# A change to a kernel

A Trainium2 kernel in raw Bass. Each change is traced through the code before it is run; then its result is given, and at the end why.

## The inputs

From the reference program:

~~~python
kernel_name = 'mk_flamingo_gated_d1_seqx_r4_3bbf6c'
~~~

The reference program's inputs, by name, type and shape:

~~~text
x: float32 [16, 256, 256]
ctx_1024: float32 [16, 256, 256]
g_xattn: float32 [1]
g_ffn: float32 [1]
L0_xattn_Wq: float32 [256, 256]
L0_xattn_bq: float32 [256]
L0_xattn_Wk: float32 [256, 256]
L0_xattn_bk: float32 [256]
L0_xattn_Wv: float32 [256, 256]
L0_xattn_bv: float32 [256]
L0_xattn_Wo: float32 [256, 256]
L0_xattn_bo: float32 [256]
L0_ffn_w_router: float32 [256, 8]
L0_ffn_w1: float32 [8, 256, 512]
L0_ffn_w3: float32 [8, 256, 512]
L0_ffn_w2: float32 [8, 512, 256]
L0_ffn_ws1: float32 [256, 512]
L0_ffn_ws3: float32 [256, 512]
L0_ffn_ws2: float32 [512, 256]
~~~

## The kernel

This version passes the check below. Parts that the changes do not touch are left out, as marked.

~~~python
from contextlib import ExitStack
import numpy as np
import concourse.bass as bass
from concourse import mybir
F32 = mybir.dt.float32
F32R = mybir.dt.float32r
I32 = mybir.dt.int32
U32 = mybir.dt.uint32
ALU = mybir.AluOpType
ACT = mybir.ActivationFunctionType
AX = mybir.AxisListType.X
P = 128
NB, L, E = 16, 256, 256
H, D = 16, 16
NX, HID = 8, 512
TC = L // P
EC = E // P
FC = HID // P
NTOK = NB * L
R = 3
RV = 4
RX = 7
RC = 2
# ... lines 24 to 29 stand in the diff
MROW = ROWS - 1
WP = 3
X2_PARTS = 4
# ... lines 33 to 53 left out
C_ID, C_UP, C_ONE, C_MROW = 0, P, 2 * P, 3 * P
# ... lines 55 to 82 left out
def moved(e, sem, value):
    if isinstance(value, int) and value <= 0:
        return
    e.wait_ge(sem, value)
class Batch:
    def __init__(self, b):
        self.b = b
        self.slot = b % R
        self.turn = b // R
        self.v_slot = b % RV
        self.x_slot = b % RX
        self.c_slot = b % RC
    def n(self, per=1, k=0):
        return self.b * per + k
def build(nc, x, ctxT, gates, wT, bqk, bv, bo, wr, wall, cst, out):
    with ExitStack() as keep:
        def sem(name):
            return keep.enter_context(nc.semaphore(name))
        def sb(stack, name, shape, dt=F32):
            return stack.enter_context(nc.sbuf_tensor(name, shape, dt))
# ... lines 103 to 107 left out
        K = sb(keep, "consts", [P, CW])
        ident = K[:, C_ID:C_ID + P]
# ... lines 110 to 122 left out
        with ExitStack() as a:
# ... lines 124 to 126 left out
            bv_s = sb(a, "bv_s", [P, EC, P])
# ... lines 128 to 134 left out
            q4 = [sb(a, f"q4_{i}", [P, H // 2, L], F32R) for i in range(R)]
# ... lines 136 to 142 left out
            mx = [sb(a, f"row_max_{i}", [P, TC, H]) for i in range(R)]
            mT = sb(a, "minus_max_T", [H, L], F32R)
            wo_h = sb(a, "wo_h", [P, EC, E], F32R)
            wo_l = sb(a, "wo_l", [P, EC, E], F32R)
            gbo = sb(a, "gated_bo", [P, E])
# ... lines 148 to 152 left out
            wt_raw = pT[:, 0:4, :]
# ... lines 154 to 156 left out
            oT_h = sb(a, "oT_h", [P, EC, L], F32R)
# ... lines 158 to 171 left out
            slot = sb(a, "slot_f", [P, TC, 2])
# ... lines 173 to 208 left out
        SS = keep.enter_context(nc.psum_tensor("bank_ss", [P, 1024], F32))
        SM = keep.enter_context(nc.psum_tensor("bank_sm", [P, 1024], F32))
        bank = [SS[:, 0:512], SS[:, 512:1024], SM[:, 0:512], SM[:, 512:1024]]
        bank += [keep.enter_context(nc.psum_tensor(f"bank{i}", [P, 512], F32)) for i in range(4, 8)]
        T2, T0, T1 = bank[5], bank[6], bank[7]
        OT = [bank[4][:, 0:L], bank[4][:, L:2 * L]]
        V_RAMP, Q_RAMP = bank[4], T1
# ... lines 216 to 221 stand in the diff
        x_in = [sem(f"x_in{i}") for i in range(2)]; c_in = sem("c_in")
        var1_ok = sem("var1_ok"); rstd1_ok = sem("rstd1_ok"); var2_ok = sem("var2_ok"); rstd2_ok = sem("rstd2_ok")
        xn_ok = sem("xn_ok"); xc_ok = sem("xc_ok"); xnT_ps = sem("xnT_ps"); xnTh_ok = sem("xnTh_ok"); xnTl_ok = sem("xnTl_ok")
        ch_ok = sem("ch_ok"); cl_ok = sem("cl_ok")
        q_ps = sem("q_ps"); qH_ok = sem("q_high_ok"); qh_ok = sem("qh_ok"); ql_ok = sem("ql_ok")
        k_ps = sem("k_ps"); kH_ok = sem("k_high_ok"); kh_ok = sem("kh_ok"); kl_ok = sem("kl_ok")
        v_ps = sem("v_ps"); vr_ok = sem("vr_ok");
        high_st = [sem(f"{side}_high_st") for side in "qk"]; low_st = [sem(f"{side}_low_st") for side in "qk"]; stk = [sem(f"stk{i}") for i in range(R)]
        sm_ps = sem("sm_ps"); mx_ok = sem("mx_ok"); mT_ps = sem("mT_ps"); mT_ok = sem("mT_ok")
        mrow = sem("mrow")
        ss_ps = sem("ss_ps"); exp_ok = sem("exp_ok"); pv_ps = sem("pv_ps"); ot_ok = sem("ot_ok")
        oq_ps = sem("oq_ps"); o_ok = sem("o_ok"); oT_ps = sem("oT_ps"); oTh_ok = sem("oTh_ok")
        oTl_ok = sem("oTl_ok"); op_ps = sem("op_ps"); xb_ok = sem("xb_ok")
        x2_ok = sem("x2_ok"); xn2_ok = sem("xn2_ok"); x2_st = sem("x2_st"); xT_st = sem("xT_st")
        xn2T_ps = sem("xn2T_ps"); xn2T_ok = sem("xn2T_ok"); lg_ps = sem("lg_ps"); lgc_ok = sem("lgc_ok"); pos_ok = sem("pos_ok"); lgd_ok = sem("lgd_ok")
# ... lines 237 to 243 stand in the diff
        gh_ok = sem("gh_ok"); gl_ok = sem("gl_ok"); w2_ps = sem("w2_ps"); last_up = sem("last_up"); last_sg = sem("last_sg"); last_g = sem("last_g"); last_gh = sem("last_gh"); last_gl = sem("last_gl"); last_w2 = sem("last_w2"); last_mix = sem("last_mix"); last_st = sem("last_st")
        y_ok = sem("y_ok"); y_st = sem("y_st"); to_in = sem("to_in"); go_ok = sem("go_ok"); tok_ok = sem("tok_ok"); x2_in = sem("x2_in")
        yg_in = [sem(f"yg_in{i}") for i in range(NB)]
        spare_ok = sem("spare_ok"); mix_ok = sem("mix_ok"); o_st = [sem(f"o_st{i}") for i in range(2)]
# ... lines 248 to 251 left out
        def among_first(batch, n):
            return batch.b < n
        def exp_bank(b, pv):
            return SM if b == NB - 1 and pv % 2 or b == NB - 2 and pv == PAIRS - 1 else SS
        def q_bank(A):
            return Q_RAMP if among_first(A, R) else T2
        def max_bank(b, p):
            return SS if b == 0 and p % 2 else SM
        def late_pair(C, S, p):
            return (S, PAIRS - LATE + p) if p < LATE else (C, p - LATE)
        def parts(rows_d, first, n):
            return rows_d[bass.ds(first, n), :].rearrange("(t p) d -> p t d", p=P)
        def clear_behind(e, lists, done):
            for k in lists:
                z = e.value_load(tab[0:1, T_Z + k:T_Z + k + 1], min_val=0, max_val=NX * REG - 2 * TR)
                e.dma_start(xs_d[bass.ds(z, 2 * TR), :].rearrange("(t p) d -> p t d", p=P),
                            zero[:, :].unsqueeze(1).to_broadcast([P, 2 * TS, XW])).then_inc(done, 16)
# ... lines 269 to 276 left out
        def _(sp):
# ... lines 278 to 287 left out
            def load_weights(w):
                sp.dma_start(wt_raw[:, w, :], wT[w].rearrange("p c n -> p (c n)")).then_inc(wt_in[w], 16)
            load_x(Batch(0))
            load_c(Batch(0))
# ... lines 292 to 296 left out
            load_x(Batch(1))
            load_weights(3)
            sp.dma_start(gt[:, :], gates).then_inc(few_in, 16)
            sp.dma_start(bv_s[:, :, :], bv).then_inc(few_in, 16)
            sp.dma_start(gbo[:, :], bo).then_inc(few_in, 16)
            sp.dma_start(wr_s[:, :, :], wr).then_inc(few_in, 16)
            def half_out(A, side):
                for high, done, st in ((0, (qH_ok, kH_ok)[side], high_st[side]), (2, (ql_ok, kl_ok)[side], low_st[side])):
                    moved(sp, st, A.n(16))
                    sp.wait_ge(done, A.n(1, 1))
                    c8 = 4 * side + high
                    sp.dma_start(qk_d[A.slot, c8:c8 + 2].rearrange("c p t -> p c t"), qk_s[:, c8:c8 + 2, :].bitcast(F32)).then_inc(st, 16)
            def terms_in(F, side):
                if among_first(F, R):
                    sp.wait_ge((q_zero, k_init)[side][F.b], 1)
                for st, terms, c8 in ((high_st[side], ((1, 2), (0, 1))[side], 4 * side), (low_st[side], ((0,), (2,))[side], 4 * side + 2)):
                    sp.wait_ge(st, F.n(16, 16))
                    rows = qk_d[F.slot, c8:c8 + 2].rearrange("c p t -> (c p) t").rearrange("(s j) t -> j s t", j=2 * D)
                    for term in terms:
# ... lines 316 to 325 stand in the diff
                    max_rows(C)
                if Eb and Eb.b > R:
                    load_c(Eb)
                if S3:
                    store_turned(S3)
                if F and not among_first(F, R):
                    sp.wait_ge(ss_ps, F.n(PAIRS, -(R - 1) * PAIRS))
                    terms_in(F, 1)
                    terms_in(F, 0)
                if A:
                    half_out(A, 1)
# ... lines 337 to 340 left out
                if A:
                    half_out(A, 0)
# ... lines 343 to 360 left out
            b0, b1, b2 = (Batch(k) for k in range(R))
            load_c(b1)
            load_x(b2)
            half_out(b0, 1)
            terms_in(b0, 1)
# ... lines 366 to 382 stand in the diff
            store_turned(Batch(NB - 3))
            load_shared(2)
            store_x2(Batch(NB - 2))
            store_turned(Batch(NB - 2))
            load_shared(3)
            store_x2(Batch(NB - 1))
            load_shared(4)
            store_turned(Batch(NB - 1))
            load_shared(5)
            sp.wait_ge(ends_ok, 1)
            clear_behind(sp, (0,), z_first)
            sp.wait_ge(sc_done[0], NB * 32)
# ... lines 395 to 407 stand in the diff
                r = tile_row(u)
                sp.wait_ge(xt_ok, u + EARLY)
                load_tile(r)
            def load_rows(u):
                r = tile_row(u)
                moved(sp, y_st, u * 32)
                sp.dma_start(to[:, :].unsqueeze(2), parts(xs_d, r, TR)[:, :, E:XW].bitcast(I32), allow_slow_non_contiguous=True).then_inc(to_in, 16)
            load_routed(2)
            load_shared(EARLY)
            load_shared(EARLY + 1)
# ... lines 418 to 424 stand in the diff
            for j in range(3):
                load_rows(last3 + j)
            def store_out(b):
# ... lines 428 to 443 left out
        def _(pe):
# ... lines 445 to 452 left out
            def weights(batch, w):
                if among_first(batch, 1):
# ... lines 455 to 476 left out
                                         w_l[p][:, W2O + k * E:W2O + (k + 1) * E]), FC)
                r.then_inc(w2_ps, 1)
            def keep_warm(at, n):
                for k in range(n):
# ... lines 481 to 487 stand in the diff
                        own = slice(ROWS * par, ROWS * par + ROWS)
                        r = pe.matmul(exp_bank(V.b, pv)[:, par * 512 + half * L:par * 512 + (half + 1) * L],
                                      k4[V.slot][own, pv, half * P:(half + 1) * P], q4[V.slot][own, pv, :],
                                      start=True, stop=True)
                r.then_inc(ss_ps, 1)
# ... lines 493 to 499 stand in the diff
                        r = pe.matmul(max_bank(B.b, p)[:, par * 512 + half * L:par * 512 + (half + 1) * L],
                                      q4[B.slot][own, p, half * P:(half + 1) * P], k4[B.slot][own, p, :],
                                      start=True, stop=True)
                r.then_inc(sm_ps, 1)
            def values(V, g):
                if g == 0:
                    if among_first(V, RV):
                        pe.wait_ge(v_init, V.b + 1)
                    pe.wait_ge(vr_ok, max(R, V.n(1, 1)))
                pe.wait_ge(exp_ok, V.n(PAIRS, 2 * g + 2))
                moved(pe, ot_ok, V.n(4, g))
                for kc in range(TC):
                    for i in range(4):
                        h = 4 * g + i
                        r = pe.matmul(OT[g % 2][PVW * i:PVW * (i + 1), :], v_s[V.v_slot][:, kc, h, :],
                                      pT[:, h % 8, kc * L:(kc + 1) * L], start=kc == 0, stop=kc == TC - 1)
                r.then_inc(pv_ps, 1)
            def transposes(bnk, src, done):
                for ic in range(EC):
                    for t in range(TC):
                        r = pe.transpose(bnk[:, ic * L + t * P:ic * L + (t + 1) * P],
                                         src[:, t, ic * P:(ic + 1) * P], ident)
                r.then_inc(done, 1)
            def attention_rows(S):
                pe.wait_ge(ot_ok, S.n(4, 4))
                for qc in range(TC):
                    for g in range(4):
                        r = pe.transpose((T0, T1)[qc][:, g * P:(g + 1) * P], oT_s[S.b % 2][:, g, qc * P:(qc + 1) * P], ident)
                    r.then_inc(oq_ps, 1)
            def project(bnk, w, oc, src_h, src_l, done):
                three(bnk[:, oc * L:(oc + 1) * L],
# ... lines 531 to 536 left out
            def turn_max(C, S2):
                pe.wait_ge(mx_ok, C.n(PAIRS, PAIRS))
                if S2:
                    pe.wait_ge(oTl_ok, S2.n(1, 1))
                else:
                    moved(pe, xnTl_ok, min(NB, C.n(1, 3)))
# ... lines 543 to 548 stand in the diff
            def project_out(S2):
                weights(S2, 3)
                pe.wait_ge(oTl_ok, S2.n(1, 1))
                for t in range(TC):
                    project_rows(T1, t, oT_h, oT_l, wo_h, wo_l, op_ps)
            def turn_norm(S2):
                pe.wait_ge(xn2_ok, S2.n(1, 1))
                pe.wait_ge(x2_ok, S2.n(1, 1))
                transposes(T1, xn2_s[S2.slot][:, :, 0:E], xn2T_ps)
            def logits(S3, at):
                if among_first(S3, 1):
# ... lines 560 to 566 left out
            def rank(S3, at):
                pe.wait_ge(oh_ok, S3.n(1, 1))
                moved(pe, acc_ok, S3.n())
                if among_first(S3, 1):
# ... lines 571 to 575 left out
            def one(i):
                A, B, C, S, S2, S3 = (stage(i, k) for k in (3, 1, 0, -1, -2, -3))
                for p in range(PAIRS):
                    V, pv = late_pair(C, S, p)
# ... lines 580 to 590 stand in the diff
                        values(S, 2)
                    if p == 1 and S3:
                        logits(S3, lg_p)
                    if p == 1 and A:
                        pe.wait_ge(cl_ok, A.n(1, 1))
                        if among_first(A, R):
# ... lines 597 to 601 left out
                            project(T2, 1, oc, c_h[A.c_slot], c_l[A.c_slot], k_ps)
                    if p == 2 and S:
                        values(S, 3)
# ... lines 605 to 619 stand in the diff
                        moved(pe, vr_ok, A.n())
                        for t in range(TC):
                            project_rows(V_RAMP, t, c_h[A.c_slot], c_l[A.c_slot], wt_h[:, 2], wt_l[:, 2], v_ps)
# ... lines 623 to 632 left out
                    if p == 4 and C:
                        values(C, 0)
                    if p == 5 and S:
                        if A:
                            pe.wait_ge(xnTl_ok, A.n(1, 1))
                        elif S2:
                            pe.wait_ge(oTl_ok, S2.n(1, 1))
                        if S2:
                            pe.wait_ge(x2_ok, S2.n(1, 1))
# ... lines 642 to 648 stand in the diff
                        if among_first(A, R):
                            moved(pe, qh_ok, A.n())
                        else:
# ... lines 652 to 657 left out
                    if p == 6 and C:
                        values(C, 1)
                    if p == 6 and S:
                        turn_out(S)
                    if p == 7 and A and not among_first(A, R):
# ... lines 663 to 682 stand in the diff
            scores_to_exp(x15, PAIRS - 1)
            values(x15, 2)
            logits(x13, lg_tail)
            project_out(x14)
            values(x15, 3)
            pe.wait_ge(w_ok, WP)
            pe.wait_ge(exp_ok, NB * PAIRS)
# ... lines 690 to 692 left out
            pe.wait_ge(x2_ok, x14.n(1, 1))
# ... lines 694 to 696 left out
            turn_norm(x14)
            up1(1, SHARED)
            logits(x14, lg_tail)
            project_out(x15)
            rank(x14, rk_tail)
# ... lines 702 to 704 left out
            pe.wait_ge(lgc_ok, x14.n(1, 1))
# ... lines 706 to 712 left out
            for g in range(3, EARLY):
                up1(g, SHARED)
                if g == 3:
                    pe.wait_ge(acc_ok, NB)
                    pe.matmul(T0[:, 0:NX], counters[:, 1, :], acc[:, 0, :], start=True, stop=True).then_inc(cnt_ps, 1)
# ... lines 718 to 732 left out
            pe.wait_ge(tab_ok, 1)
# ... lines 734 to 765 left out
        def _(act):
            act.sem_inc(y_ok, 1)
            def high_weights(w):
                act.wait_ge(wt_in[w], 16)
                act.activation(wt_h[:, w, :, :] if w < 3 else wo_h[:, :, :], wt_raw[:, w, :].rearrange("p (c n) -> p c n", c=EC), ACT.Copy).then_inc(wth_ok, 1)
            def high_context(Eb):
                act.wait_ge(c_in, Eb.n(16, 16))
                moved(act, v_ps, Eb.n(2, -2 * (RC - 1)))
                act.activation(c_h[Eb.c_slot][:, :, :], c_s[:, :, :], ACT.Copy).then_inc(ch_ok, 1)
            def clear_k(i):
                act.activation(k4[i][:, :, :], K[:, C_MROW:C_MROW + 1].unsqueeze(2).to_broadcast([P, H // 2, L]), ACT.Copy).then_inc(k_init[i], 1)
            def clear_q(i):
                act.activation(q4[i][:, :, :], zero[:, 0:1].unsqueeze(2).to_broadcast([P, H // 2, L]), ACT.Copy).then_inc(q_zero[i], 1)
            act.wait_ge(zero_ok, 1)
            high_context(Batch(0))
            for w in W_ORDER:
                high_weights(w)
            def probs(V, pv):
                if pv == 0 and among_first(V, 1):
                    act.wait_ge(wtl_ok, 4)
                    act.wait_ge(bo_ps, 1)
                act.wait_ge(ss_ps, V.n(PAIRS, pv + 1))
                moved(act, pv_ps, V.n(4, pv // 2 - 1))
                act.activation(pT[:, 2 * (pv % 4):2 * (pv % 4) + 2, :].rearrange("p h t -> p (h t)"),
                               exp_bank(V.b, pv)[:, :], ACT.Exp, scale=D ** -0.5).then_inc(exp_ok, 1)
            def head_out(V, g):
                if V:
                    act.wait_ge(pv_ps, V.n(4, g + 1))
                    moved(act, oq_ps, V.n(2, -2))
                    act.activation(oT_s[V.b % 2][:, g, :], OT[g % 2], ACT.Copy).then_inc(ot_ok, 1)
            def from_bank(dst, bnk, ps, b, used, count, done):
# ... lines 797 to 802 stand in the diff
                moved(act, xT_st, S3.n(16))
                from_bank(xn2T, T1, xn2T_ps, S3, lg_ps, S3.n(), xn2T_ok)
            def router_exp(S3):
                act.wait_ge(lgd_ok, S3.n(1, 1))
                act.activation(ex[S3.slot][:, :, :], lgd[S3.slot][:, :, :], ACT.Exp).then_inc(ex_ok, 1)
            def one(i):
                Eb, A, F, C, S, S3 = (stage(i, k) for k in (4, 3, 2, 0, -1, -3))
                def q_or_k(side, bnk, ps, half):
                    if half == 0:
# ... lines 812 to 815 left out
                        moved(act, (ql_ok, kl_ok)[side], A.n())
                    else:
                        moved(act, low_st[side], A.n(16))
                    for oc in range(EC):
                        dst = qk_s[:, 4 * side + 2 * half + oc, :]
                        r = act.activation(dst.bitcast(F32) if half else dst, bnk[:, oc * L:(oc + 1) * L], ACT.Identity,
                                           bias=bqk_s[:, 2 * side + oc:2 * side + oc + 1])
                    r.then_inc(((qH_ok, qh_ok), (kH_ok, kh_ok))[side][half], 1)
                def before(p):
                    if p == 0 and F:
                        act.wait_ge(v_ps, F.n(2, 2))
# ... lines 827 to 836 stand in the diff
                        q_or_k(1, T2, k_ps, 0)
                    if p == 3:
                        head_out(S, 3)
                    if p == (2 if A and A.b == 0 else 3) and A:
                        from_bank(xnT_h, T0, xnT_ps, A, q_ps, A.n(2), xnTh_ok)
                    if p == 5:
                        head_out(C, 0)
                    if p == 6 and A:
                        q_or_k(0, q_bank(A), q_ps, 0)
                    if p == 7:
                        head_out(C, 1)
                    if p == 7 and S:
                        out_high(S)
                def behind(p):
# ... lines 851 to 863 left out
                    if i == SPLIT_AT and p in (1, 3, 5):
                        n = p // 2
                        act.wait_ge(w_in[n], 16)
                        act.activation(w_h0[:, part(n)], wraw[:, part(n)], ACT.Copy).then_inc(w_used, 1)
                    if i == NB - 1 and p == 1:
                        x_high_shared(0, 0)
                for p in range(PAIRS):
                    before(p)
                    V, pv = late_pair(C, S, p)
# ... lines 873 to 880 left out
                if A and among_first(A, 1):
                    act.wait_ge(few_in, 64)
                    act.activation(gate[:, :], gt[:, :], ACT.Tanh).then_inc(gate_ok, 1)
                    act.activation(counters[:, :, :].rearrange("p n q -> p (n q)"), K[:, C_UP:C_UP + 2 * P], ACT.Copy).then_inc(count_ok, 1)
            def x_high_shared(j, g):
                act.wait_ge(xs_in[j % 2], 16 * (j // 2) + 16)
                moved(act, h3_ps, g)
                act.activation(xg_h[:, :, :], xsT[j % 2][:, :, :], ACT.Copy).then_inc(xh_ok, 1)
            def x_high_routed(g):
                act.wait_ge(xt_ok, g + 1)
                act.wait_ge(h3_ps, g)
                act.activation(xg_h[:, :, :], psX[:, :].rearrange("p (c t) -> p c t", c=EC), ACT.Copy).then_inc(xh_ok, 1)
# ... lines 893 to 898 left out
            def g_high(g):
                act.wait_ge(g_ok, g + 1)
                moved(act, w2_ps, g)
                act.activation(gT_h[:, :, :], gg[:, :, :], ACT.Copy).then_inc(gh_ok, 1)
            def y_early(g):
                act.wait_ge(w2_ps, g + 1)
                act.activation(ysh[:, g, :], psY[:, :], ACT.Copy).then_inc(y_ok, 1)
            def y_before(g, sent):
                act.wait_ge(w2_ps, g)
                moved(act, y_st, sent * 32)
                act.activation(y_s[:, :, :].rearrange("p t d -> p (t d)"), psY[:, :], ACT.Copy).then_inc(y_ok, 1)
            iterations(act, one)
            x13, x14, x15 = (Batch(NB - k) for k in (3, 2, 1))
# ... lines 912 to 944 left out
            act.wait_ge(tab_ok, 1)
# ... lines 946 to 969 left out
            for n in range(2):
# ... lines 971 to 973 left out
                act.activation(fin_h[:, 2 * n:2 * n + 2, :], gg[:, 2 * n:2 * n + 2, :], ACT.Copy).then_inc(last_gh, 1)
        @block.vector
        def _(v):
# ... lines 977 to 984 left out
            def link(ins):
                mark(ins)
                settle()
            link(v.memset(zero[:, :], 0.0))
            link(v.tensor_copy(acc[:, :, :].rearrange("p t e -> p (t e)"), zero[:, 0:TC * NX]))
            v.tensor_copy(spare_v[:, :], acc[:, 0, 0:1].bitcast(F32)).then_inc(zero_ok, 1)
            def clear_q(i):
                v.tensor_copy(q4[i][:, :, :], zero[:, 0:1].unsqueeze(2).to_broadcast([P, H // 2, L])).then_inc(q_zero[i], 1)
            def clear_k(i):
                v.tensor_copy(k4[i][:, :, :], K[:, C_MROW:C_MROW + 1].unsqueeze(2).to_broadcast([P, H // 2, L])).then_inc(k_init[i], 1)
# ... lines 995 to 997 left out
            def weights_low(first, count):
                for n, w in list(enumerate(W_ORDER))[first:first + count]:
                    v.wait_ge(wth_ok, n + 1)
                    rest, high = (wt_l[:, w], wt_h[:, w]) if w < 3 else (wo_l[:, :, :], wo_h[:, :, :])
                    v.tensor_tensor(rest, wt_raw[:, w, :].rearrange("p (c n) -> p c n", c=EC), high.bitcast(F32), ALU.subtract).then_inc(wtl_ok, 1)
            def scale_gates():
                v.wait_ge(gate_ok, 1)
                link(v.tensor_scalar(gsc[:, 0:1], gate[:, 1:2], 1.0 / 3.0, None, ALU.mult))
                link(v.tensor_scalar(gsc[:, 1:2], gate[:, 1:2], 2.0 / 3.0, None, ALU.mult))
# ... lines 1007 to 1013 stand in the diff
            v.wait_ge(zero_ok, 1)
            clear_q(0)
# ... lines 1016 to 1027 left out
            def add_eps(mv, done):
                settle()
                v.tensor_scalar(mv[:, :, 1], mv[:, :, 1], 1e-5, None, ALU.add).then_inc(done, 1)
# ... lines 1031 to 1038 stand in the diff
                for t in range(TC):
                    r = v.max(m8[:, t, :], at[:, t * NX:(t + 1) * NX])
                link(r)
# ... lines 1042 to 1044 left out
                moved(v, ex_ok, S3.n(1, 1 - R))
                v.tensor_tensor(lgd[S3.slot][:, :, :], m8[:, :, :], m8[:, :, 0:1].to_broadcast([P, TC, NX]), ALU.subtract).then_inc(lgd_ok, 1)
            def masks(S3):
                v.wait_ge(lgc_ok, S3.n(1, 1))
                link(v.tensor_tensor(oh[:, :, :, :],
                                     K[:, C_TI:C_TI + NX].unsqueeze(1).unsqueeze(1).to_broadcast([P, TC, 2, NX]),
                                     top[:, :, 0:2].unsqueeze(3).to_broadcast([P, TC, 2, NX]), ALU.is_equal))
                link(v.tensor_tensor(msk[:, :, :], oh[:, :, 0, :], oh[:, :, 1, :], ALU.add))
                v.tensor_tensor(acc[:, 1, :], acc[:, 0, :].bitcast(F32), msk[:, 0, :].bitcast(F32), ALU.add).then_inc(oh_ok, 1)
            def positions(S3, at):
                v.wait_ge(rk_ps, S3.n(1, 1))
                v.tensor_tensor(pos[:, :, :], at.rearrange("p (t e) -> p t e", t=TC),
                                K[:, C_EB:C_EB + NX].unsqueeze(1).to_broadcast([P, TC, NX]), ALU.add).then_inc(pos_ok, 1)
            def list_slots(S3):
                v.wait_ge(pos_ok, S3.n(1, 1))
                link(v.tensor_tensor(pr[:, :, :, :], oh[:, :, :, :], pos[:, :, :].unsqueeze(2).to_broadcast([P, TC, 2, NX]), ALU.mult))
                link(v.tensor_reduce(slot[:, :, :], pr[:, :, :, :], AX, ALU.add))
                moved(v, sc_done[1], S3.n(32, -32))
                v.tensor_copy(slot_i[S3.b % 2][:, :, :], slot[:, :, :]).then_inc(slot_ok, 1)
                v.tensor_tensor(acc[:, 0, :], acc[:, 1, :].bitcast(F32), msk[:, 1, :].bitcast(F32), ALU.add).then_inc(acc_ok, 1)
            def score_sum(S3):
                v.wait_ge(ex_ok, S3.n(1, 1))
                link(v.tensor_reduce(ssum[:, :], ex[S3.slot][:, :, :], AX, ALU.add))
# ... lines 1068 to 1072 left out
            def residual(S2):
# ... lines 1074 to 1076 left out
                v.scalar_tensor_tensor(x2_s[:, :, :], T1[:, :].rearrange("p (t d) -> p t d", t=TC), gate[:, 0:1],
                                       x_s[S2.x_slot][:, :, :], ALU.mult, ALU.add).then_inc(x2_ok, 1)
# ... lines 1079 to 1081 left out
            def residual_variance(S2):
                mean_and_variance(bst2, bmv2)
                add_eps(bmv2, var2_ok)
            def norm(S2):
                v.wait_ge(rstd2_ok, S2.n(1, 1))
                moved(v, sc_done[1], S2.n(32, 32 - R * 32))
                for t in range(TC):
                    r = v.tensor_scalar(xn2_s[S2.slot][:, t, 0:E], x2_s[:, t, :], bmv2[:, t, 0:1], rstd2[:, t:t + 1], ALU.subtract, ALU.mult)
                r.then_inc(xn2_ok, 1)
# ... lines 1091 to 1101 left out
            def out_low(S):
                v.wait_ge(oTh_ok, S.n(1, 1))
                low(oT_l[:, :, :], bank_chunks(T0), oT_h[:, :, :]).then_inc(oTl_ok, 1)
            def one(i):
                Eb, A, B, S, S2, S3, S4 = (stage(i, k) for k in (4, 3, 1, -1, -2, -3, -4))
# ... lines 1107 to 1127 left out
                def behind(p):
# ... lines 1129 to 1139 left out
                    if p == 3 and A:
                        v.wait_ge(xnTh_ok, A.n(1, 1))
                        low(xnT_l[:, :, :], bank_chunks(T0), xnT_h[:, :, :]).then_inc(xnTl_ok, 1)
# ... lines 1143 to 1158 left out
                for p in range(PAIRS):
                    before(p)
                    if B:
                        row_max(B, p)
# ... lines 1163 to 1169 left out
                if A and among_first(A, R - 1):
                    clear_v(A.b + 1)
                if A and A.b == 0:
                    scale_gates()
# ... lines 1174 to 1180 stand in the diff
                low(xg_l[:, :, :], xsT[j % 2][:, :, :], xg_h[:, :, :]).then_inc(xl_ok, 1)
            def turn_rows(g):
                v.wait_ge(xg_in, g * 64 + 64)
# ... lines 1184 to 1200 left out
            iterations(v, one)
            x13, x14, x15 = (Batch(NB - k) for k in (3, 2, 1))
            best_two(x13, lg_tail)
# ... lines 1204 to 1214 stand in the diff
            best_two(x14, lg_tail)
            masks(x14)
            g_low(0)
            residual(x15)
            residual_stats(x15)
            residual_variance(x15)
            positions(x14, rk_tail)
            x_low_shared(2, 2)
            list_slots(x14)
            norm(x15)
# ... lines 1225 to 1233 left out
            v.wait_ge(cnt_ps, 1)
            link(v.tensor_copy(cnt[:, :], T0[:, 0:NX]))
            link(v.tensor_tensor(tabf[:, T_Z:T_Z + NX], cnt[:, :], K[:, C_EB:C_EB + NX], ALU.add))
            v.tensor_copy(tab[0:1, T_Z:T_Z + NX], tabf[0:1, T_Z:T_Z + NX]).then_inc(ends_ok, 1)
            gated(3)
            x_low_shared(4, 4)
            link(v.tensor_tensor(tge[:, :, :], cnt[:, :].unsqueeze(2).to_broadcast([P, NX, NTHR]),
                                 K[:, C_THR:C_THR + NTHR].unsqueeze(1).to_broadcast([P, NX, NTHR]), ALU.is_gt))
            link(v.tensor_reduce(ntl[:, :], tge[:, :, :], AX, ALU.add))
# ... lines 1243 to 1266 left out
            v.tensor_copy(tab[0:1, T_N:TW], tabf[0:1, T_N:TW]).then_inc(tab_ok, 1)
# ... lines 1268 to 1273 left out
            v.wait_ge(tab_ok, 1)
# ... lines 1275 to 1291 left out
            def add_late(j):
                v.wait_ge(w2_ps, end + (j + 1 - EARLY))
                v.scalar_tensor_tensor(x2a[:, j, :], psY[:, :], gsc[:, 0:1], x2a[:, j, :], ALU.mult, ALU.add).then_inc(y_ok, 1)
# ... lines 1295 to 1350 left out
            v.scalar_tensor_tensor(o_o[b % 2][:, :, :].rearrange("p t d -> p (t d)"), psY[:, :], gsc[:, 0:1], x2a[:, b, :], ALU.mult, ALU.add).then_inc(mix_ok, 1)
            b = NB - 1
            v.wait_ge(o_st[b % 2], (b // 2) * 16)
            for t in range(TS):
                v.wait_ge(last_w2, t + 1)
                v.scalar_tensor_tensor(o_o[b % 2][:, t, :], (psX, psH1[0])[t][:, t * E:(t + 1) * E], gsc[:, 0:1],
                                       x2a[:, b, t * E:(t + 1) * E], ALU.mult, ALU.add).then_inc(last_mix, 1)
        @block.gpsimd
        def _(po):
# ... lines 1360 to 1362 left out
            def cut(k, p, tiles=None, which=range(WP)):
                for i in which:
                    po.wait_ge(w_in[i], 16 * (k + 1))
                    if tiles is not None and i == 0:
                        po.wait_ge(w2_ps, tiles)
                    po.tensor_copy(w_h[p][:, part(i)], wraw[:, part(i)]).then_inc(w_used, 1)
                    po.wait_ge(w_used, k * WP + i + 1)
                    for half in range(2):
                        at = slice(part(i).start + half * WSZ // WP // 2, part(i).start + (half + 1) * WSZ // WP // 2)
                        r = po.tensor_tensor(w_l[p][:, at], wraw[:, at], w_h[p][:, at].bitcast(F32), ALU.subtract)
                    r.then_inc(w_ok, 1)
                    if k < NX:
                        load_w(k + 1, i)
            def carry(n):
                po.wait_ge(spare_ok, n + 1)
                po.tensor_tensor(spare_p[:, 1:2], spare_p[:, 0:1], spare_p[:, 0:1], ALU.add).then_inc(spare_ok, 1)
# ... lines 1379 to 1384 left out
            def add_bias(S2):
                if among_first(S2, 1):
                    po.wait_ge(gbo_ok, 1)
                xr = x_s[S2.x_slot]
                po.tensor_tensor(xr[:, :, :], xr[:, :, :], gbo[:, :].unsqueeze(1).to_broadcast([P, TC, E]), ALU.add).then_inc(xb_ok, 1)
            def scatter(S3, k):
                if k == 0:
                    po.wait_ge(slot_ok, S3.n(1, 1))
                else:
                    po.wait_ge(sc_done[0], S3.n(32, 32))
                    moved(po, sc_done[1], S3.n(32))
                own = (C_T2, C_T3)[k] + S3.n(TC)
                po.tensor_copy(xn2_s[S3.slot][:, :, E].bitcast(I32), K[:, own:own + TC]).then_inc(tok_ok, 1)
                po.wait_ge(tok_ok, S3.n(2, k + 1))
                carry(S3.n(2, k))
                for t in range(TC):
                    po.indirect_dma_start(
                        out=xs_d, out_offset=bass.IndirectOffsetOnAxis(ap=slot_i[S3.b % 2][:, t, k:k + 1].bitcast(U32), axis=0),
                        in_=xn2_s[S3.slot][:, t, :], in_offset=None).then_inc(sc_done[k], 16)
            def one(i):
                Eb, A, S2, S3, S4 = (stage(i, k) for k in (4, 3, -2, -3, -4))
                def leave_low(side, high_ok, done):
                    po.wait_ge(high_ok, A.n(1, 1))
                    high, rest = (qk_s[:, 4 * side + 2 * half:4 * side + 2 * half + 2, :] for half in range(2))
                    po.tensor_tensor(rest, rest.bitcast(F32), high.bitcast(F32), ALU.subtract).then_inc(done, 1)
                if S2 and S2.b <= LAST_X - 2:
                    add_bias(S2)
                if A:
                    leave_low(1, kh_ok, kl_ok)
                if S4:
                    scatter(S4, 0)
                if i in BIAS_AT:
                    for b in BIAS_AT[i]:
                        add_bias(Batch(b))
# ... lines 1419 to 1421 left out
                if Eb and among_first(Eb, R) and Eb.b > 0:
                    context_low()
                if Eb:
                    root(bmv, rstd, var1_ok, Eb, rstd1_ok)
                    if Eb.b == 0:
# ... lines 1427 to 1432 stand in the diff
                if Eb and not among_first(Eb, R):
                    context_low()
                if Eb and NB // 2 <= Eb.b < NB // 2 + WP:
# ... lines 1436 to 1442 stand in the diff
                        load_w(1, n)
                if S4:
                    scatter(S4, 1)
                if i == NB - 1:
# ... lines 1447 to 1458 stand in the diff
            root(bmv2, rstd2, var2_ok, x15, rstd2_ok)
            cut(1, 0, which=(1,))
            scatter(x14, 0)
            scatter(x14, 1)
# ... lines 1463 to 1472 stand in the diff
                po.wait_ge(to_in, g * 16 + 16)
                po.wait_ge(y_ok, g + 2)
                po.wait_ge(go_ok, g)
                po.tensor_tensor(go[:, 1:2], go[:, 0:1], go[:, 0:1], ALU.add).then_inc(go_ok, 1)
# ... lines 1477 to 1482 left out
            for e in range(NX):
# ... lines 1484 to 1486 left out
                if more:
                    cut(e + 2, (e + 1) % 2, tb, which=(0, 1))
                scatter_y(tb)
                if more:
                    cut(e + 2, (e + 1) % 2, which=(2,))
                with po.Fori(tb + 1, te) as g:
# ... lines 1493 to 1500 left out
            po.tensor_tensor(go[:, 1:2], go[:, 0:1], go[:, 0:1], ALU.add).then_inc(go_ok, 1)
# ... lines 1502 to 1539 left out
~~~

## The check

Each version is built for the chip and then run in the instruction-level simulator with its race detector on. The run must end, and the outputs must be finite and agree with the reference within bounds. A version can fail by a data race, a semaphore race, a deadlock, NaN or inf, wrong values, a read of memory that it has not written, or a refusal by the build. The simulator fills memory that was never written with NaN and refuses most reads of bytes that still belong to an earlier tile. The race detector takes semaphore waits and drains, with what follows from them, as order. Queue order serves between TensorE's matmuls and transposes, except in the row-tile case below; on another engine it does not order a compute instruction's write after an earlier compute instruction's read, whatever the distance. It also counts as data races, when nothing orders them, two engines on one PSUM bank and 32-partition quadrant, reads included; two matmuls from different row tiles of one tiling mode into one bank and quadrant; and two Pool instructions in which different Q7 cores both read or both write the same 16 partitions, the cores being counted from each operand's start partition. A wait on an engine's compute instruction covers its earlier compute instructions. Most reads of SBUF or PSUM bytes last written under another tensor's name are refused, padding included.

## Change 1, to the kernel above

~~~diff
--- before.py
+++ after.py
@@ -24,6 +24,7 @@
 AHEAD = 4
 W_ORDER = (1, 0, 2, 3)
 PAIRS = H // 2
+HALF = PAIRS // 2
 LATE = 2
 ROWS = 64
 GAP = ROWS // D
@@ -216,6 +217,7 @@
         mT_p, lg_p, rk_p = T0[0:H, 0:L], T1[:, 0:TC * NX], T2[:, 0:TC * NX]
         rk_tail = bank[4][:, 0:TC * NX]
         lg_tail = T2[:, TC * NX:2 * TC * NX]
+        first_mT = (mT[0:2 * HALF, :], oT_h[0:2 * HALF, 0, :])
         psX, psY, psH1, psH3 = bank[4], bank[5], bank[2:4], bank[0:2]
         k_in = sem("k_in"); wt_in = [sem(f"wt_in{w}") for w in range(4)]; wth_ok = sem("wth_ok"); wtl_ok = sem("wtl_ok"); few_in = sem("few_in"); bqk_in = sem("bqk_in")
         zero_ok = sem("zero_ok"); q_zero = [sem(f"q_zero{i}") for i in range(R)]; k_init = [sem(f"k_init{i}") for i in range(R)]; v_init = sem("v_init"); gate_ok = sem("gate_ok"); count_ok = sem("count_ok"); bo_ps = sem("bo_ps"); gbo_ok = sem("gbo_ok")
@@ -237,7 +239,7 @@
         ex_ok = sem("ex_ok"); oh_ok = sem("oh_ok"); rk_ps = sem("rk_ps"); slot_ok = sem("slot_ok")
         sc_done = [sem(f"sc_done{k}") for k in range(2)]; acc_ok = sem("acc_ok")
         chain = sem("chain")
-        cnt_ps = sem("cnt_ps"); tab_ok = sem("tab_ok"); ends_ok = sem("ends_ok"); z_first = sem("z_first"); z_done = sem("z_done"); z_pool = sem("z_pool");
+        cnt_ps = sem("cnt_ps"); tab_ok = sem("tab_ok"); ends_ok = sem("ends_ok"); z_first = sem("z_first"); z_done = sem("z_done");
         w_in = [sem(f"w_in{i}") for i in range(WP)]; w_used = sem("w_used"); w_ok = sem("w_ok")
         xg_in = sem("xg_in"); xs_in = [sem(f"xs_in{i}") for i in range(2)]; xt_ok = sem("xt_ok"); xh_ok = sem("xh_ok"); xl_ok = sem("xl_ok")
         h1_ps = sem("h1_ps"); h3_ps = sem("h3_ps"); sg_ok = sem("sg_ok"); g_ok = sem("g_ok")
@@ -316,10 +318,16 @@
                         dst = (q4, k4)[side][F.slot][term:P:GAP, :, :]
                         sp.dma_start(dst.bitcast(F32), rows).then_inc(stk[F.slot], 16)
             def max_rows(C):
-                sp.wait_ge(mT_ok, C.n(1, 1))
+                sp.wait_ge(mT_ok, C.n(1, 2))
                 for par in range(2):
                     row = ROWS * par + MROW
-                    sp.dma_start(q4[C.slot][row:row + 1, :, :].bitcast(F32), mT[8 * par:8 * par + 8, :].bitcast(F32)).then_inc(mrow, 16)
+                    sp.dma_start(q4[C.slot][row:row + 1, :, :].bitcast(F32), mT[par:H:2, :].bitcast(F32)).then_inc(mrow, 16)
+            def first_rows(half):
+                sp.wait_ge(mT_ok, half + 1)
+                for par in range(2):
+                    row = ROWS * par + MROW
+                    sp.dma_start(q4[0][row:row + 1, HALF * half:HALF * half + HALF, :].bitcast(F32),
+                                 first_mT[half][par:2 * HALF:2, :].bitcast(F32)).then_inc(mrow, 16)
             def one(i):
                 X, Eb, A, F, C, S2, S3 = (stage(i, k) for k in (5, 4, 3, 2, 0, -2, -3))
                 if C and C.b > 0:
@@ -366,17 +374,18 @@
             load_c(b2)
             half_out(b0, 0)
             load_x(Batch(3))
+            terms_in(b0, 0)
             half_out(b1, 1)
-            terms_in(b0, 0)
             load_c(Batch(3))
+            terms_in(b1, 1)
             half_out(b1, 0)
-            terms_in(b1, 1)
             load_x(Batch(4))
             terms_in(b1, 0)
+            first_rows(0)
             half_out(b2, 1)
+            half_out(b2, 0)
+            first_rows(1)
             terms_in(b2, 1)
-            half_out(b2, 0)
-            max_rows(b0)
             terms_in(b2, 0)
             for i in range(NB):
                 one(i)
@@ -395,13 +404,12 @@
             sp.wait_ge(sc_done[1], NB * 32)
             sp.wait_ge(z_first, 16)
             load_tile(0)
-            clear_behind(sp, (2, 4, 6), z_done)
+            clear_behind(sp, (1, 2), z_done)
             sp.wait_ge(xt_ok, EARLY + 1)
             load_tile(TR)
             sp.wait_ge(tab_ok, 1)
             total = sp.value_load(tab[0:1, T_N:T_N + 1], min_val=2 * NX, max_val=NT)
-            sp.wait_ge(z_done, 16 * 3)
-            sp.wait_ge(z_pool, 16 * 4)
+            sp.wait_ge(z_done, 16 * 2)
             def tile_row(u):
                 return sp.value_load(tab[0:1, bass.ds(u, 1)], min_val=0, max_val=NX * REG - TR)
             def load_routed(u):
@@ -418,7 +426,15 @@
             last3 = sp.value_load(tab[0:1, T_L3:T_L3 + 1], min_val=2 * NX - 3, max_val=NT - 3)
             load_routed(3)
             load_rows(0)
-            with sp.Fori(1, last3) as u:
+            for u in range(1, 2 * NX - 5):
+                if u % 2 and u > 1:
+                    sp.wait_ge(z_done, 16 * ((u + 3) // 2))
+                load_routed(u + 3)
+                load_rows(u)
+                if u % 2 and (u + 5) // 2 < NX:
+                    clear_behind(sp, ((u + 5) // 2,), z_done)
+            sp.wait_ge(z_done, 16 * (NX - 1))
+            with sp.Fori(2 * NX - 5, last3) as u:
                 load_routed(u + 3)
                 load_rows(u)
             load_routed(total)
@@ -481,7 +497,9 @@
                     pe.matmul(at, wt_h[:, 1, 0, 0:P], wt_h[:, 1, :, :].rearrange("p c n -> p (c n)"), start=True, stop=True)
             def scores_to_exp(V, pv):
                 if pv == 0:
-                    pe.wait_ge(mrow, V.n(32, 32))
+                    pe.wait_ge(mrow, V.n(32, 64) if V.b else 32)
+                if V.b == 0 and pv == HALF:
+                    pe.wait_ge(mrow, 64)
                 moved(pe, exp_ok, V.n(PAIRS, pv - (V.b * PAIRS + pv > (NB - 1) * PAIRS - 2)))
                 for par in range(2):
                     for half in range(TC):
@@ -493,7 +511,9 @@
             def scores_to_max(B, p):
                 if p == 0:
                     pe.wait_ge(stk[B.slot], B.turn * 96 + 96)
-                moved(pe, mx_ok, B.n(PAIRS, p - among_first(B, 1)))
+                moved(pe, mx_ok, B.n(PAIRS, p - (among_first(B, 1) or B.b == 1 and p == 0)))
+                if among_first(B, 1) and p == 1:
+                    pe.wait_ge(gbo_ok, 1)
                 for par in range(2):
                     for half in range(TC):
                         own = slice(ROWS * par, ROWS * par + MROW)
@@ -543,6 +563,12 @@
                 for qc in range(TC):
                     r = pe.transpose(mT_p[:, qc * P:(qc + 1) * P], mx[C.slot][:, qc, :], ident)
                 r.then_inc(mT_ps, 1)
+            def turn_first(half):
+                pe.wait_ge(mx_ok, HALF * half + HALF)
+                moved(pe, mT_ok, half)
+                for qc in range(TC):
+                    r = pe.transpose(T0[0:2 * HALF, qc * P:(qc + 1) * P], mx[0][:, qc, 2 * HALF * half:2 * HALF * (half + 1)], ident)
+                r.then_inc(mT_ps, 1)
             def turn_out(S):
                 pe.wait_ge(o_ok, S.n(1, 1))
                 transposes(T0, o_s, oT_ps)
@@ -580,11 +606,14 @@
                     if V:
                         scores_to_exp(V, pv)
                     if B and among_first(B, 1) and p == 0:
-                        keep_warm(SS[:, 0:512], 14)
-                    if B and B.b == 1 and p == 1:
                         keep_warm(SS[:, 0:512], 4)
+                    if B and among_first(B, 1) and p == HALF + 1:
+                        pe.wait_ge(xnTl_ok, A.n(1, 1))
+                        turn_first(0)
                     if B:
                         scores_to_max(B, p)
+                    if p == 0 and C and among_first(C, 1):
+                        turn_first(1)
                     if p == 0 and C and not among_first(C, 1):
                         turn_max(C, S2)
                     if p == 0 and S:
@@ -605,15 +634,13 @@
                     if p == 2 and A:
                         pe.wait_ge(xn_ok, A.n(1, 1))
                         if C:
-                            pe.wait_ge(mT_ok, C.n(1, 1))
+                            pe.wait_ge(mT_ok, C.n(1, 2))
                         if S2:
                             pe.wait_ge(oTl_ok, S2.n(1, 1))
                         else:
                             moved(pe, xnTl_ok, A.n())
                         if A.b == 0:
                             pe.wait_ge(k_in, 16)
-                        if A.b == 2:
-                            pe.wait_ge(gbo_ok, 1)
                         transposes(T0, xn_s, xnT_ps)
                     if p == 3 and A and among_first(A, R):
                         weights(A, 2)
@@ -642,7 +669,7 @@
                         if among_first(S, 1):
                             pe.wait_ge(gbo_ok, 1)
                         if C:
-                            pe.wait_ge(mT_ok, C.n(1, 1))
+                            pe.wait_ge(mT_ok, C.n(1, 2))
                         attention_rows(S)
                     if p == 5 and A:
                         pe.wait_ge(xnTl_ok, A.n(1, 1))
@@ -663,20 +690,16 @@
                         pe.wait_ge(qh_ok, A.n(1, 1))
                         for t in range(TC):
                             project_rows(T2, t, c_h[A.c_slot], c_l[A.c_slot], wt_h[:, 2], wt_l[:, 2], v_ps)
-                    if p == 7 and A and A.b == 1:
+                    if p == 7 and A and A.b == 0:
                         pe.wait_ge(few_in, 64)
                         pe.wait_ge(wt_in[3], 16)
                         for k in range(EC):
-                            r = pe.matmul(T0[:, 0:E], bv_s[:, k, :], wt_raw[:, 3, k * E:(k + 1) * E], start=k == 0, stop=k == EC - 1)
+                            r = pe.matmul(SS[:, 512:512 + E], bv_s[:, k, :], wt_raw[:, 3, k * E:(k + 1) * E], start=k == 0, stop=k == EC - 1)
                         r.then_inc(bo_ps, 1)
                     if p == 7 and S2:
                         if S:
                             pe.wait_ge(o_ok, S.n(1, 1))
                         turn_norm(S2)
-                if B and among_first(B, 1):
-                    pe.wait_ge(mx_ok, PAIRS - 1)
-                    keep_warm(SM[:, 0:512], 4)
-                    turn_max(B, None)
             iterations(pe, one)
             x13, x14, x15 = (Batch(NB - k) for k in (3, 2, 1))
             scores_to_exp(x15, PAIRS - 2)
@@ -797,6 +820,9 @@
                 act.wait_ge(ps, b.n(1, 1))
                 moved(act, used, count)
                 act.activation(dst[:, :, :], bnk[:, :].rearrange("p (c t) -> p c t", c=EC), ACT.Copy).then_inc(done, 1)
+            def first_max(half):
+                act.wait_ge(mT_ps, half + 1)
+                act.activation(first_mT[half], T0[0:2 * HALF, 0:L], ACT.Copy, scale=-1.0).then_inc(mT_ok, 1)
             def out_high(S):
                 from_bank(oT_h, T0, oT_ps, S, op_ps, S.n(2), oTh_ok)
             def norm_out(S3):
@@ -827,10 +853,14 @@
                         moved(act, pv_ps, F.n(4, -4 * (RV - 1)))
                         act.activation(v_s[F.v_slot][:, :, :, 0:D], (V_RAMP if among_first(F, R) else T2)[:, :].rearrange("p (t h d) -> p t h d", t=TC, h=H),
                                        ACT.Copy).then_inc(vr_ok, 1)
-                    if p == 0 and C:
-                        act.wait_ge(mT_ps, C.n(1, 1))
-                        moved(act, mrow, C.n(32))
+                    if p == 0 and C and among_first(C, 1):
+                        first_max(1)
+                    if p == 0 and C and not among_first(C, 1):
+                        act.wait_ge(mT_ps, C.n(1, 2))
+                        moved(act, mrow, C.n(32, 32))
                         act.activation(mT[:, :], mT_p, ACT.Copy, scale=-1.0).then_inc(mT_ok, 1)
+                    if p == HALF + 1 and i == -1:
+                        first_max(0)
                     if p == 1:
                         head_out(S, 2)
                     if p == 2 and A:
@@ -1007,7 +1037,7 @@
             def out_bias():
                 v.wait_ge(bo_ps, 1)
                 v.wait_ge(few_in, 64)
-                link(v.tensor_tensor(gbo[:, :], T0[:, 0:E], gbo[:, :], ALU.add))
+                link(v.tensor_tensor(gbo[:, :], SS[:, 512:512 + E], gbo[:, :], ALU.add))
                 v.tensor_scalar(gbo[:, :], gbo[:, :], gate[:, 0:1], None, ALU.mult).then_inc(gbo_ok, 1)
             def bank_chunks(bnk):
                 return bnk[:, :].rearrange("p (c t) -> p c t", c=EC)
@@ -1031,8 +1061,8 @@
             def row_max(B, p):
                 v.wait_ge(sm_ps, B.n(PAIRS, p + 1))
                 if p == 0:
-                    moved(v, mT_ps, B.n(1, 1 - R))
-                v.tensor_reduce(mx[B.slot][:, :, :].rearrange("p t (r q) -> p r t q", r=2)[:, :, :, p],
+                    moved(v, mT_ps, B.n(1, 2 - R))
+                v.tensor_reduce(mx[B.slot][:, :, :].rearrange("p t (q r) -> p r t q", r=2)[:, :, :, p],
                                 max_bank(B.b, p)[:, :].rearrange("p (r t k) -> p r t k", r=2, t=TC), AX, ALU.max).then_inc(mx_ok, 1)
             def best_two(S3, at):
                 v.wait_ge(lg_ps, S3.n(1, 1))
@@ -1174,7 +1204,7 @@
                     mark(v.tensor_copy(zero[:, E:E + 1].bitcast(I32), K[:, C_PAD:C_PAD + 1]))
                 if A and A.b == 1:
                     out_bias()
-                if A and A.b == R - 1:
+                if A and A.b == R:
                     clear_v(R)
             def x_low_shared(j, g):
                 v.wait_ge(xh_ok, g + 1)
@@ -1204,11 +1234,11 @@
             masks(x13)
             residual(x14)
             residual_stats(x14)
+            residual_variance(x14)
+            norm(x14)
             positions(x13, rk_tail)
-            residual_variance(x14)
             list_slots(x13)
             divide(x15)
-            norm(x14)
             x_low_shared(1, 1)
             out_low(x15)
             gated(0)
@@ -1427,6 +1457,8 @@
                         context_low()
                     moved(po, xnT_ps, Eb.n())
                     po.tensor_tensor(xn_s[:, :, :], x_s[Eb.x_slot][:, :, :], bmv[:, :, 0:1].to_broadcast([P, TC, E]), ALU.subtract).then_inc(xc_ok, 1)
+                    if A and among_first(A, 1):
+                        leave_low(0, qh_ok, ql_ok)
                     po.wait_ge(rstd1_ok, Eb.n(1, 1))
                     po.wait_ge(xc_ok, Eb.n(1, 1))
                     po.tensor_tensor(xn_s[:, :, :], xn_s[:, :, :], rstd[:, :].unsqueeze(2).to_broadcast([P, TC, E]), ALU.mult).then_inc(xn_ok, 1)
@@ -1436,7 +1468,7 @@
                     load_w(0, Eb.b - NB // 2)
                 if S2:
                     root(bmv2, rstd2, var2_ok, S2, rstd2_ok)
-                if A:
+                if A and not among_first(A, 1):
                     leave_low(0, qh_ok, ql_ok)
                 if i == NB - 1:
                     for n in range(WP):
@@ -1447,12 +1479,12 @@
                     scatter(S3, 0)
             iterations(po, one)
             x13, x14, x15 = (Batch(NB - k) for k in (3, 2, 1))
-            scatter(Batch(NB - 4), 1)
             po.wait_ge(oh_ok, x13.n(1, 1))
             po.wait_ge(exp_ok, NB * PAIRS)
             po.wait_ge(mx_ok, NB * PAIRS)
+            cut(1, 0, which=(0,))
             root(bmv2, rstd2, var2_ok, x14, rstd2_ok)
-            cut(1, 0, which=(0,))
+            scatter(Batch(NB - 4), 1)
             scatter(x13, 0)
             scatter(x13, 1)
             po.wait_ge(oh_ok, x14.n(1, 1))
@@ -1463,10 +1495,6 @@
             scatter(x15, 0)
             scatter(x15, 1)
             cut(1, 0, which=(2,))
-            po.wait_ge(ends_ok, 1)
-            po.wait_ge(sc_done[0], NB * 32)
-            po.wait_ge(sc_done[1], NB * 32)
-            clear_behind(po, (1, 3, 5, 7), z_pool)
             po.wait_ge(tab_ok, 1)
             cut(2, 1)
             def scatter_y(g):
~~~

### Trace

1. Hunks in order.
- Constant `HALF` = 4; the tuple `first_mT` (rows 0:8 of `mT`, rows 0:8 of `oT_h[:, 0, :]`).
- `z_pool` removed.
- SP: `max_rows` waits one count higher and reads `mT[par:H:2]`; new `first_rows`; ramp reordered; list clearing moved into an unrolled loop on `z_done`.
- PE: `mrow` waits, the `mx_ok` bound, a `gbo_ok` wait, `turn_first`, less `keep_warm`, the bias product moved to `SS[:, 512:768]` one iteration earlier.
- ACT: `first_max`; batch 0 split in two.
- DVE: `out_bias` reads SS; `mx` column order (q r); `clear_v(R)` one iteration later; tail reordered.
- Pool: `leave_low(0)` earlier for batch 0; tail order; its clears removed.

2. Head order. `row_max` writes column 2p+r, so half 0 (p 0..3) fills columns 0..7 and half 1 fills 8..15. `turn_first(half)` transposes columns 8·half..8·half+7 into `T0[0:8]`. `first_rows` takes rows par, par+2, par+4, par+6 to q4 pairs 4·half..4·half+3. For the later batches `mT[par:H:2]` has 8 rows for 8 pairs. Shapes and meaning agree.

3. Counts on `mT_ps` and `mT_ok`. Batch 0 gives 2, batch C gives C+2. The waits `C.n(1, 2)` ask 2 for batch 0, 3 for batch 1, 17 for batch 15. `row_max` asks `B.n(1, 2 - R)`: B=3 reuses slot 0 and asks 2, which is both turns of batch 0. These close.

4. T0 in the ramp. At i=-1, p=2, xn of batch 2 is transposed into T0. `turn_first(0)` at p=5 waits `xnTl_ok` 3, so both readers are done. `turn_first(1)` at i=0, p=0 does `moved(pe, mT_ok, 1)`, so ACT has read the first half. At i=0, p=2 the `mT_ok` wait of 2 precedes the next T0 write. No conflict here.

5. Can the ramp deadlock? SP runs `first_rows(0)` after `terms_in(b1, 0)`; it needs `mT_ok` 1, hence `mx_ok` 4 and `stk[0]` 96, whose six DMAs SP issued earlier. Batch 2's k and q need `high_st` and `low_st` of batch 1, also issued earlier. `first_rows(1)` needs `turn_first(1)` at i=0, p=0, which precedes PE's first use of `mrow`. No cycle in the printed lines.

6. SS for the bias. The product is written at i=-3, p=7. `out_bias` runs on DVE at A.b=1. The `keep_warm` at i=-1 uses `SS[:, 0:512]`, another bank. The first max in `SS` is p=1 of batch 0; it waits `gbo_ok` first. Batch 1, p=0: the bound 8+0-1 = 7 covers p=6 of batch 0, the last SM user. Exp scores enter SS at i=0, p=2, after `turn_first(1)` waited `mx_ok` 8. Closed.

7. List clears. SP issues lists 1, 2 and waits 32. u=1: tile 4 lies in list at most 2 (two tiles per list at least); clear 3. u=3: wait 48, tile 6 in list at most 3; clear 4. u=5: 64; u=7: 80; u=9: 96, clear 7. After: 16·7 = 112. Every `z_done` wait asks the full amount issued so far, so no later increment can stand in. The removed Pool clears had only `z_pool` waits, also removed.

8. Now `mrow`, another semaphore with several DMAs. `first_rows(0)` issues two DMAs, +16 each; `first_rows(1)` two more. PE waits:
`pe.wait_ge(mrow, V.n(32, 64) if V.b else 32)` at pv 0, then 64 at pv 4. Question: can the 32 be met by DMAs of the second half while one of the first half is still running?

9. Where the wait stands: `late_pair` gives V=0, pv=0 at i=0, p=2. `turn_first(1)` stands at i=0, p=0, before it. So by the time PE waits for 32, ACT may have run `first_max(1)`, raised `mT_ok` to 2, and released `first_rows(1)`.

10. Does anything hold `first_rows(1)` until the first 32 has arrived? Between them SP runs `half_out(b2, 1)` and `half_out(b2, 0)`, which wait on `high_st`, `low_st`, `kH_ok`, `kl_ok`, `qH_ok`, `ql_ok`. None follows from `mrow`. `first_rows(1)` itself waits `mT_ok` 2; ACT's `first_max(1)` waits only `mT_ps` 2; PE's `turn_first(1)` waits `mx_ok` 8 and `mT_ok` 1. ACT's first `mrow` wait is `C.n(32, 32)` = 64 for batch 1, later. `first_mT[1]` lies in `oT_h`, so no buffer reuse forces a wait either.

11. Nor does the SP queue order it: the Trainium skill's DMA page says completion is not FIFO per issuing engine, and that two DMAs in flight on one semaphore can satisfy a wait before the first has landed. So `mrow` ≥ 32 can be met by one first-half DMA and one second-half DMA, and PE could read row MROW of `q4[0]`, pairs 0..3, unwritten by the other. The old `max_rows` was free of this: 32 was the whole amount issued, and ACT held the next batch with `moved(act, mrow, C.n(32))`. The 64 at pv 4 and 96 for batch 1 count everything, so only the 32 is ambiguous.

12. `mT` and `oT_h` overwrite: ACT waits 64 before batch 1's `mT` write, and `out_high` of batch 0 (i=1, p=7) stands behind that. Fine.

13. Tail. `norm(x14)` needs `rstd2_ok`; Pool runs `root` before `scatter(Batch(NB - 4), 1)`. It also needs `sc_done[1]` 14·32-64 = 384, batches 0..11, whose scatters were issued in the loop. `list_slots(x13)` likewise needs 384. No cycle seen. `leave_low(0)` for batch 0 waits `qh_ok` 1, which depends on that batch's earlier `xn_ok`. `clear_v(3)` at i=0 precedes batch 3's values.

14. Weighing: arithmetic, banks and order close, save the `mrow` wait of 32. It is present on every build, since no printed line orders the second pair of increments after that wait or after the first pair. A race detector that checks which increments can meet a wait should report it as a semaphore race; the accompanying data race on `q4[0]` comes second. The forecast is a semaphore race on `mrow`.

Verdict before the run: it fails with a semaphore race (chance of passing: 17 in 100).

### Result

The version failed with a semaphore race.

~~~text
SemaphoreRace: PE (I-1835) waits for semaphore $156 mrow >= 32, which can be met by SP (I-128) (incremented it to 16), SP (I-129) (incremented it to 32) and also by SP (I-129) (incremented it to 32), SP (I-143) (incremented it to 48): on hardware the wait may pass after either.
~~~

## Trying a fix

Steps 8 to 11 found this: PE (I-1835) waits for `mrow` 32, while I-128 and I-129 are the `first_rows(0)` pair and I-143, reaching 48, belongs to `first_rows(1)`. The second pair must start only after 32 has arrived, so SP needs that wait.

~~~diff
--- before.py
+++ after.py
@@ -325,4 +325,5 @@
             def first_rows(half):
                 sp.wait_ge(mT_ok, half + 1)
+                moved(sp, mrow, 32 * half)
                 for par in range(2):
                     row = ROWS * par + MROW
~~~

SP now waits for `mrow` 32 before the second pair, so those increments follow the ones that PE's wait counts. The 64 and 96 counts stay unchanged. The new wait depends only on two DMAs already issued, so it closes no cycle. Batch 1's pair follows ACT's wait for 64. The remaining risk is a fault in the ramp, the moved clears or the reordered tail that this race hid; the traced counts there close. Chance of passing: 77 in 100.

The patched version passed the check.

The run confirms that the added wait closes the semaphore race and that the ramp, the moved clears and the reordered tail pass as they stand together; none was tested alone, and the patched version was not run on a chip. The patch cures the fault. It gives up the overlap of the two pairs, and SP's later DMAs wait behind it. A semaphore of its own for the first pair, with the waits on `mrow` recounted, should also serve.

## Why change 1 failed

Among equal DMA increments such as these, one that a wait did not count is safe only when it is ordered after the wait or after the increments that the wait counted. The Trainium skill's page on DMA gives the ground: completion is not FIFO per issuing engine. Before the change batch 0 had one pair, awaited whole, and ACT's `moved(act, mrow, C.n(32))` held the next. A chip is exposed too: a row of `q4[0]` may not have landed; the resulting error is not run.

The trace in hindsight. Steps 9 to 11 decided it, and they hold.

Step 7's "had only `z_pool` waits" is true only of the waits for the clears' completion: the removed Pool block also carried waits on `ends_ok` 1 and on both `sc_done` at `NB * 32`, 512. The loop's `z_done` counts, 48 to 112, recount correctly.

Because the patched version adds only one wait on `mrow`, its pass settles for the simulator the doubts about the T0 and SS reuse, the clears and the tail order. Step 5 limits its deadlock finding to printed lines.

To carry over. When two groups of DMAs raise the same semaphore and a wait counts only the first, check that the second group's increments are ordered after that wait or after the increments that it counted. Otherwise add one of these orders, for example by making the second group's issuer wait for the first group's count, or wait for the whole amount, or give the groups separate semaphores.
